# A change to a kernel

A Trainium2 kernel in Tile. Each change is traced through the code before it is run; then its result is given, and at the end why.

## The inputs

From the reference program:

~~~python
kernel_name = 'mk_macaron_d2_jaxref_r8_13ceb9'
~~~

The reference program's inputs, by name, type and shape:

~~~text
L0_attn_x: float32 [8, 256, 128]
L0_attn_w_qkv: float32 [384, 128]
L0_attn_b_qkv: float32 [384]
L0_attn_w_lepe: float32 [128, 1, 3]
L0_attn_b_lepe: float32 [128]
L0_ffn_router_w: float32 [64, 128]
L0_ffn_w_gate: float32 [64, 128, 96]
L0_ffn_w_up: float32 [64, 128, 96]
L0_ffn_w_down: float32 [64, 96, 128]
L0_ffn_ws_gate_up: float32 [128, 192]
L0_ffn_ws_down: float32 [96, 128]
L1_attn_Wq: float32 [128, 1024]
L1_attn_bq: float32 [1024]
L1_attn_Wk: float32 [128, 1024]
L1_attn_Wv: float32 [128, 1024]
L1_attn_Wproj: float32 [1024, 128]
L1_attn_bproj: float32 [128]
L1_attn_Wr: float32 [128, 160]
L1_attn_br: float32 [160]
L1_attn_b_nd: float32 [10, 128]
L1_ffn_Wg: float32 [128, 8]
L1_ffn_bg: float32 [8]
L1_ffn_W1: float32 [8, 128, 512]
L1_ffn_b1: float32 [8, 512]
L1_ffn_W2: float32 [8, 512, 128]
L1_ffn_b2: float32 [8, 128]
~~~

## The kernel

This version passes the check below. Parts that the changes do not touch are left out, as marked.

~~~python
import itertools
import math
from contextlib import ExitStack
import numpy as np
import concourse.bass as bass
import concourse.tile as tile
from concourse import mybir
from concourse._compat import with_exitstack
from concourse.masks import make_identity
F32 = mybir.dt.float32
I32 = mybir.dt.int32
AF = mybir.ActivationFunctionType
ALU = mybir.AluOpType
AX = mybir.AxisListType
PSUM = bass.MemoryType.PSUM
DRAM = bass.MemoryType.DRAM
P = 128
T = 2048
NT = T // P
C = 128
NB0 = 8
N0 = 256
# ... lines 23 to 28 left out
ZW = 512
LARGE = 12582912.0
XW = C + 2 * E0
H1 = 16
DQ = 64
NR = 10
MAXLEN = 128
NEG = -1000000000.0
# ... lines 37 to 43 stand in the diff
        self.turn = 0
        nc = self.nc
        self.const = ctx.enter_context(tc.tile_pool(name="const", bufs=1))
        const = self.const
        self.X = const.tile([P, NT, C], F32, name="X")
# ... lines 49 to 51 left out
        self.I = const.tile([P, P], F32, name="I")
        make_identity(nc, self.I)
        self.eps = const.tile([P, 1], F32, name="eps")
# ... lines 55 to 60 left out
    def layernorm(self, pool, psum, tag, xnT, keep=None):
# ... lines 62 to 68 left out
        rs = pool.tile([P, NT], F32, name="ln_rs")
        nc.scalar.activation(rs, mv[:, :, 1], AF.Sqrt, bias=self.eps)
        nc.vector.reciprocal(rs, rs)
        for q in range(4):
            ps = psum.tile([P, 512], F32, tag=tag, name="ln_ps")
# ... lines 74 to 81 left out
    def load_l0(self, pool):
# ... lines 83 to 102 left out
        w["zero"] = pool.tile([P, ZW], F32, name="zeros0")
# ... lines 104 to 129 left out
        w["same"] = pool.tile([P, 16], F32, name="w_same")
# ... lines 131 to 165 left out
    def _l0_ffn(self, s, rows, y8):
        nc, tc, w = self.nc, self.tc, self.w0
        big = s.enter_context(tc.tile_pool(name="f0_big", bufs=1))
# ... lines 169 to 173 left out
        psx = s.enter_context(tc.tile_pool(name="f0_psx", bufs=2, space=PSUM))
        NS = E0 // 4
        def gathered(n):
            G = pool.tile([P, 2, XW], F32, name="G", bufs=8)
# ... lines 178 to 186 left out
        def turned(n, G):
            pt = psx.tile([P, 2, P], F32, tag="pt", name="ptx")
            for k in range(2):
                nc.tensor.transpose(pt[:, k, :], G[:, k, 0:C], self.I)
            xb = pool.tile([P, 2 * P], F32, name="xb")
# ... lines 192 to 217 left out
        def hidden_T(h):
            pt = psx.tile([F0, 2, P], F32, tag="pth", name="pth")
# ... lines 220 to 224 left out
        def results(n, hT, wc, to):
            py = psx.tile([P, 2, C], F32, tag="py", name="py")
# ... lines 227 to 238 left out
            for k in range(2):
                i = nc.gpsimd.indirect_dma_start(
# ... lines 241 to 244 left out
                    bounds_check=K0 * T - 1,
# ... lines 246 to 248 left out
        def shared(b):
# ... lines 250 to 259 left out
            ps = psx.tile([P, 2, C], F32, tag="py", name="psh")
# ... lines 261 to 268 left out
        turn, hid, hidT = {}, {}, {}
        aside = None
        for n in range(NS + 3):
# ... lines 272 to 282 left out
            if n >= 3:
                _, wc, to = turn.pop(n - 3)
# ... lines 285 to 287 left out
    def l0_lists(self, s, xnT, toki, rows):
        nc, tc, w = self.nc, self.tc, self.w0
        big = s.enter_context(tc.tile_pool(name="l0_big", bufs=1))
# ... lines 291 to 298 left out
        rs = big.tile([P, NT], F32, name="rs")
# ... lines 300 to 303 left out
        upto = big.tile([P, NT, E0], F32, name="upto")
        psum = s.enter_context(tc.tile_pool(name="l0_ps", bufs=2, space=PSUM))
        acc = big.tile([P, 4, P], F32, name="acc")
        def quarter(q):
            cs = slice(4 * q, 4 * q + 4)
            full = [P, 4, E0]
            xg = pool.tile([P, 4, XW], F32, name="xg", bufs=3)
            pt = psum.tile([P, 512], F32, tag="pt", name="pt")
            for k in range(4):
                c = 4 * q + k
                nc.scalar.activation(
# ... lines 315 to 317 left out
                    bias=nb[:, c : c + 1],
# ... lines 319 to 324 left out
            pl = psum.tile(full, F32, tag="pg", name="pl")
# ... lines 326 to 331 left out
            pr = pool.tile(full, F32, name="pr", bufs=3)
# ... lines 333 to 340 left out
            sel = pool.tile(full, F32, name="sel", bufs=3)
# ... lines 342 to 372 left out
            at = pool.tile(full, F32, name="at")
# ... lines 374 to 404 left out
        self.in_turn([quarter(q) for q in range(4)])
        own = big.tile([P, 4, 8, 16], F32, name="own")
        sh = [P, 4, 8, 16]
# ... lines 408 to 413 left out
        pf = psum.tile([P, 512], F32, tag="pt", name="pf")
# ... lines 415 to 431 left out
    def _l0_attn(self, s, y8, y8_next, dr):
        nc, tc, w = self.nc, self.tc, self.w0
        big = s.enter_context(tc.tile_pool(name="a0_big", bufs=1))
        pool = s.enter_context(tc.tile_pool(name="a0", bufs=2))
        psum = s.enter_context(tc.tile_pool(name="a0_ps", bufs=1, space=PSUM))
        scale = 1.0 / math.sqrt(D0)
        def bank(name):
            return psum.tile([P, 512], F32, tag="ps", name=name, bufs=6)
        zero = big.tile([P, ZW], F32, name="zeros")
# ... lines 441 to 445 left out
        ys, lns, xns, xnT = {}, {}, {}, {}
        def load(c):
            ys[c] = pool.tile([P, K0 * C], F32, name="y8b")
# ... lines 449 to 455 left out
        def norm(b):
# ... lines 457 to 463 left out
            rs = pool.tile([P, 2], F32, name="ln_rs")
            nc.scalar.activation(rs, mv[:, :, 1], AF.Sqrt, bias=self.eps)
            lns[b] = mv, rs
        def normed(b):
            mv, rs = lns.pop(b)
            nc.vector.reciprocal(rs, rs)
            xs = self.X[:, 2 * b : 2 * b + 2, :]
            xn = pool.tile([P, 2, C], F32, name="ln_xn")
            for u in range(2):
                nc.vector.tensor_scalar(
                    xn[:, u, :], xs[:, u, :], mv[:, u, 0:1], rs[:, u : u + 1],
                    ALU.subtract, ALU.mult,
                )
            xns[b] = xn
        def normed_T(b):
            xn = xns.pop(b)
            ps = psum.tile([P, 512], F32, tag="pt", name="ln_ps")
# ... lines 481 to 484 left out
        NQ, NV = 2, 3
# ... lines 486 to 496 left out
        def heads_T(qk, which, name):
            dst = pool.tile([P, 4, N0], F32, name=name)
            for u in range(2):
                pt = bank("pth")
# ... lines 501 to 511 left out
        def project(b):
            v1 = V1[b % NV]
            f = pool.tile([P, 2, 3 * C], F32, name="qkv", bufs=1)
            for u in range(2):
                pq = bank("pq")
# ... lines 517 to 528 left out
        def rotate(b):
# ... lines 530 to 532 left out
            sh = [P, 2, 2 * H0, D0 // 2]
            r = Rs[b] = [pool.tile(sh, F32, name=f"rope{i}", bufs=1) for i in range(4)]
            for u in range(2):
                one = sh[:1] + sh[2:]
                cos, sin = (w["rope"][:, k, u, :].unsqueeze(1).to_broadcast(one) for k in range(2))
                x1, x2 = mv[:, u, :, :, 0], mv[:, u, :, :, 1]
                for i, (x, y) in enumerate(((x1, cos), (x2, sin), (x1, sin), (x2, cos))):
                    nc.gpsimd.tensor_tensor(r[i][:, u], x, y, ALU.mult)
        def place(b):
            qk, r = QK[b % NQ], Rs.pop(b)
# ... lines 543 to 546 left out
        def lepe(b):
            pv = psum.tile([P, 512], F32, tag="pt", name="pv")
# ... lines 549 to 565 left out
        def lepe_add(b):
            le, _ = les.pop(b)
            pl = psum.tile([P, 512], F32, tag="pt", name="pl")
# ... lines 569 to 574 left out
        def products(first, second):
            todo, out = [], {}
            for jj in range(2):
                if first is not None:
                    b, i = first
                    h, jp = 2 * i + jj, i % 2
                    ps = out[0, jj] = bank("ps1").rearrange("p (u n) -> p u n", u=2)
                    todo.append((ps, i // 2, 2 * jp + jj, QTs[b], KTs[b], None))
                if second is not None:
                    b, i = second
                    jp = 1 - i % 2
                    ps = out[1, jj] = bank("ps2").rearrange("p (u n) -> p u n", u=2)
# ... lines 587 to 602 left out
        def with_largest(b, g):
            qm = QMs[b, g] = pool.tile([P, N0], F32, name="QM", bufs=4)
            pt = psum.tile([P, 512], F32, tag="pt", name="ptm")
# ... lines 606 to 615 left out
                self._po = psum.tile([P, 2, N0], F32, tag="pa", name="po")
# ... lines 617 to 630 left out
        def finish(b):
            OT = OTs.pop(b)
            for u in range(2):
                pt = psum.tile([P, H0, 32], F32, tag=("pt", "pa")[u], name="ptb")
# ... lines 635 to 642 left out
                at = pool.tile([P, C], F32, name="at")
# ... lines 644 to 677 left out
        LAG = 4
# ... lines 679 to 733 left out
    def load_l1(self, pool):
# ... lines 735 to 754 left out
        w["ones"] = pool.tile([P, P], F32, name="w_ones")
# ... lines 756 to 767 left out
        def count(name, pattern, base, step, shape):
            w[name] = pool.tile(shape, F32, name=f"w_{name}")
            nc.gpsimd.iota(
                w[name],
                pattern,
                base=base,
# ... lines 774 to 790 stand in the diff
            w[key] = pool.tile([P, H1 * DQ], F32, name=f"w_{key}")
            nc.sync.dma_start(w[key], a[src])
            yield
        w["proj"] = pool.tile([P, H1 // 2, C], F32, name="w_proj")
        nc.sync.dma_start(w["proj"], a["L1_attn_Wproj"].rearrange("(k p) c -> p k c", p=P))
        yield
        w["bq"] = pool.tile([P, H1 // 2], F32, name="w_bq")
        nc.sync.dma_start(w["bq"], a["bq_t"])
        w["bproj"] = pool.tile([P, C], F32, name="w_bproj")
        nc.sync.dma_start(w["bproj"], a["L1_attn_bproj"].partition_broadcast(P))
        yield
        w["r"] = pool.tile([P, H1, NR], F32, name="w_r")
        nc.sync.dma_start(w["r"], a["L1_attn_Wr"].rearrange("c (h n) -> c h n", n=NR))
        w["rp"] = pool.tile([P, H1, 32], F32, name="w_rp")
        nc.gpsimd.memset(w["rp"], 0.0)
        nc.gpsimd.tensor_copy(w["rp"][:, :, 0:NR], w["r"])
        w["brp"] = pool.tile([P, 4], F32, name="w_brp")
        nc.gpsimd.memset(w["brp"], 0.0)
        w["bnd"] = pool.tile([P, MAXLEN], F32, name="w_bnd")
        nc.gpsimd.memset(w["bnd"], 0.0)
        for j in range(4):
            r = slice(32 * j, 32 * j + NR)
            yield
            nc.sync.dma_start(w["bnd"][r, :], a["b_nd_r"])
            for g in range(4):
                at = (4 * (g % 2) + j) * NR
                nc.sync.dma_start(
                    w["brp"][r, g : g + 1], a["br_t"][at : at + NR, g // 2 : g // 2 + 1]
                )
    def l1_fill(self, dr, neg, zero):
        nc = self.nc
        for row in dr["bias"]:
            for t in itertools.chain(*row):
                nc.sync.dma_start(
                    bass.AP(t.tensor, t.offset, [[2 * P, P], [2 * P * P, 4], [1, P]]),
# ... lines 826 to 843 stand in the diff
            y = pool.tile([P, G, K0, C], F32, name="y8g")
# ... lines 845 to 854 stand in the diff
            eng.tensor_tensor(X[:, 2:4], X[:, 2:4], y[:, 2:4, 0, :], ALU.add)
            nc.vector.tensor_tensor(X[:, 0:2], X[:, 0:2], ps, ALU.add)
        XS = pool.tile([P, G, XR], F32, name="XS")
        st = pool.tile([P, G, 6], F32, name="rt_st")
        mv = pool.tile([P, G, 2], F32, name="rt_mv")
        for g in range(G):
            nc.vector.bn_stats(st[:, g, :], X[:, g, :])
        for g in range(G):
            nc.vector.bn_aggr(mv[:, g, :], st[:, g, :])
        rs = pool.tile([P, G], F32, name="rt_rs")
        nc.scalar.activation(rs, mv[:, :, 1], AF.Sqrt, bias=self.eps)
        yield
        nc.vector.reciprocal(rs, rs)
# ... lines 868 to 874 stand in the diff
                nc.scalar.activation(
                    xn, X[:, g, :], AF.Identity, bias=nb[:, g : g + 1], scale=rs[:, g : g + 1]
                )
            else:
                nc.vector.tensor_scalar(
                    xn, X[:, g, :], mv[:, g, 0:1], rs[:, g : g + 1], ALU.subtract, ALU.mult
                )
            nc.tensor.transpose(pt[:, g * P : (g + 1) * P], xn, self.I)
# ... lines 883 to 889 stand in the diff
        nc.vector.tensor_tensor(lg, pl, w["bg"].unsqueeze(1).to_broadcast(full), ALU.add)
        m = pool.tile([P, G], F32, name="rt_m")
        nc.vector.tensor_reduce(m, lg, AX.X, ALU.max)
        pr = pool.tile(full, F32, name="rt_pr")
        nc.vector.tensor_tensor(pr, lg, m.unsqueeze(2).to_broadcast(full), ALU.subtract)
        nc.scalar.activation(pr, pr, AF.Exp)
        sh = [P, G, E1, E1]
        gt = pool.tile(sh, F32, name="rt_gt", bufs=1)
        eq = pool.tile(sh, F32, name="rt_eq", bufs=1)
        other = lg.unsqueeze(2).to_broadcast(sh)
        own = lg.unsqueeze(3).to_broadcast(sh)
        nc.vector.tensor_tensor(eq, other, own, ALU.is_equal)
        nc.vector.tensor_tensor(gt, other, own, ALU.is_gt)
        nc.vector.tensor_tensor(eq, eq, w["low"].unsqueeze(1).to_broadcast(sh), ALU.mult)
        nc.vector.tensor_tensor(gt, gt, eq, ALU.add)
        rank = pool.tile(full, F32, name="rt_rank")
        nc.vector.tensor_reduce(rank, gt, AX.X, ALU.add)
        sel = pool.tile(full, F32, name="rt_sel")
        nc.vector.tensor_scalar(sel, rank, 1.5, None, ALU.is_lt)
# ... lines 909 to 918 stand in the diff
        sm = pool.tile([P, G], F32, name="rt_sm")
        nc.vector.tensor_reduce(sm, pr, AX.X, ALU.add)
        nc.vector.tensor_tensor(pr, sel, pr, ALU.mult)
        nc.vector.tensor_reduce(m, pr, AX.X, ALU.add)
        nc.vector.scalar_tensor_tensor(m, sm, 1e-9, m, ALU.mult, ALU.add)
        nc.vector.reciprocal(m, m)
        nc.vector.scalar_tensor_tensor(
            XS[:, :, C : C + E1], pr, 0.5, m.unsqueeze(2).to_broadcast(full), ALU.mult, ALU.mult
        )
        nc.vector.tensor_tensor(
            XS[:, :, C + E1 : XR],
            rank,
            w["t2"][:, c0 : c0 + G].unsqueeze(2).to_broadcast(full),
            ALU.add,
        )
        one = pool.tile([P, G, 2, E1], F32, name="rt_one")
        for k in range(2):
            nc.vector.tensor_scalar(one[:, :, k, :], rank, float(k), None, ALU.is_equal)
        to = pool.tile(full, F32, name="rt_to")
        nc.vector.tensor_tensor(to, pf, w["row0"].unsqueeze(1).to_broadcast(full), ALU.add)
        nc.vector.tensor_tensor(
            one, one, to.unsqueeze(2).to_broadcast([P, G, 2, E1]), ALU.mult
        )
        at = pool.tile([P, G, 2], F32, name="rt_at")
        nc.vector.tensor_reduce(at, one, AX.X, ALU.add)
        ati = pool.tile([P, G, 2], I32, name="rt_ati")
        nc.vector.tensor_copy(ati, at)
# ... lines 946 to 966 stand in the diff
    def apart(self, inst, group):
# ... lines 968 to 982 stand in the diff
        nb = big.tile([P, E1], F32, name="nb")
        nc.vector.tensor_reduce(nb, nj, AX.X, ALU.add)
        ends = big.tile([P, E1], F32, name="ends")
        up = big.tile([P, E1, E1], F32, name="up")
        nc.vector.tensor_tensor(up, w["upto"], nb.unsqueeze(1).to_broadcast([P, E1, E1]), ALU.mult)
        nc.vector.tensor_reduce(ends, up, AX.X, ALU.add)
        past = big.tile([P, NBLK, E1 + 1], F32, name="past")
        nc.vector.memset(past[:, :, 0:1], 1.0)
        sh = [P, NBLK, E1]
        nc.vector.tensor_tensor(
            past[:, :, 1:],
            w["blk"].unsqueeze(2).to_broadcast(sh),
            ends.unsqueeze(1).to_broadcast(sh),
            ALU.is_ge,
        )
        tmp = big.tile(sh, F32, name="tmp")
        num = big.tile([P, 3, NBLK], F32, name="num")
        nc.vector.tensor_reduce(num[:, 0, :], past[:, :, 1:], AX.X, ALU.add)
        nc.vector.tensor_scalar(num[:, 0, :], num[:, 0, :], float(E1 - 1), None, ALU.min)
        nc.vector.tensor_tensor(tmp, past[:, :, 1:], nb.unsqueeze(1).to_broadcast(sh), ALU.mult)
        first = big.tile([P, NBLK], F32, name="first")
        nc.vector.tensor_reduce(first, tmp, AX.X, ALU.add)
        j = big.tile([P, NBLK], F32, name="j")
        nc.vector.tensor_tensor(j, w["blk"], first, ALU.subtract)
# ... lines 1007 to 1033 stand in the diff
                ints[0:1, which, i : i + k],
                engines=[engine],
                min_val=0,
                max_val=top,
                skip_runtime_bounds_check_because="counted from the blocks above, and clamped",
            )
            return vals
        SP, PE = mybir.EngineType.SP, mybir.EngineType.PE
        STEP = 8
        es, rs, ws = {}, {}, {}
        def weights(i):
# ... lines 1045 to 1051 stand in the diff
            )
            b1 = pool.tile([P, KF], F32, name="b1b", bufs=4)
            nc.sync.dma_start(
                b1, self.a["b1_t"][:, bass.ds(es[i], 1), :].rearrange("p e k -> p (e k)")
            )
# ... lines 1057 to 1066 stand in the diff
            own = pool.tile([P, 2, E1], F32, name="e_own")
            nc.vector.tensor_tensor(
                own,
                xb[:, C:XR].rearrange("p (k e) -> p k e", k=2),
                is_[:, i, :].unsqueeze(1).to_broadcast([P, 2, E1]),
                ALU.mult,
            )
            wv = pool.tile([P, 2], F32, name="e_wv", bufs=6)
            nc.vector.tensor_reduce(wv, own, AX.X, ALU.add)
            to = pool.tile([P, 1], I32, name="e_to", bufs=6)
            nc.vector.tensor_tensor(to, wv[:, 1:2], bad[:, i : i + 1], ALU.add)
# ... lines 1078 to 1103 stand in the diff
                    h[:, k, :],
                    w["2"][:, k * C :][:, bass.ds(ws[i], C)],
                    start=(k == 0),
                    stop=(k == KF - 1),
                )
# ... lines 1109 to 1122 stand in the diff
        last = None
        for i in range(NBLK + 1):
            if i + 3 < NBLK:
                ww[i + 3] = weights(i + 3)
                got[i + 3] = rows(i + 3)
            if i > 2:
                next(loads, None)
            if i + 1 < NBLK:
                tr[i + 1] = turned(i + 1, got.pop(i + 1))
            if i < NBLK:
                xT, wv, to = tr.pop(i)
                h = hidden(i, xT, *ww.pop(i))
# ... lines 1135 to 1175 stand in the diff
            X = self.X[:, 4 * q : 4 * q + 4, :]
            st = pool.tile([P, 4, 6], F32, name="ln_st")
            mv = pool.tile([P, 4, 2], F32, name="ln_mv")
            for k in range(4):
                nc.vector.bn_stats(st[:, k, :], X[:, k, :])
            for k in range(4):
                nc.vector.bn_aggr(mv[:, k, :], st[:, k, :])
            rs = pool.tile([P, 4], F32, name="ln_rs")
            nc.scalar.activation(rs, mv[:, :, 1], AF.Sqrt, bias=self.eps)
# ... lines 1185 to 1191 stand in the diff
                    xn, X[:, k, :], AF.Identity, bias=nb[:, k : k + 1], scale=rs[:, k : k + 1]
                )
                nc.tensor.transpose(ps[:, k * P : (k + 1) * P], xn, self.I)
            self.evac(0, xnT[:, q * 512 : (q + 1) * 512], ps)
# ... lines 1196 to 1202 stand in the diff
                            pr[32 * j : 32 * j + 32, i, :],
                            w["rp"][:, 4 * (2 * k + i) + j, :],
                            xnT[:, b * N0 : (b + 1) * N0],
                            start=True,
                            stop=True,
                        )
                gs = slice(2 * k, 2 * k + 2)
                nc.vector.tensor_tensor(
                    RT[:, gs, :], pr, w["brp"][:, gs].unsqueeze(2).to_broadcast([P, 2, N0]), ALU.add
# ... lines 1212 to 1219 stand in the diff
                        pg[j][:, g * P : (g + 1) * P],
                        RT[32 * j : 32 * j + 32, g, u * P : (u + 1) * P],
                        w["bnd"][32 * j : 32 * j + 32, :],
                        start=True,
                        stop=True,
                    )
            ESv = ES.rearrange("p (g j) d -> p j g d", j=4)
            for j in range(4):
                self.evac(j, ESv[:, j], pg[j].rearrange("p (g d) -> p g d", g=NQ))
            for g in range(NQ):
                t = gdram[b % 2][u][g]
                nc.sync.dma_start(
                    bass.AP(t.tensor, t.offset + P, [[2 * P, P], [2 * P * P, 4], [1, P]]),
                    ES[:, 4 * g : 4 * g + 4, :],
# ... lines 1234 to 1240 stand in the diff
                nc.sync.dma_start(
                    EX[:, :, cut],
                    bass.AP(t.tensor, at, [[2 * P - 1, P], [2 * P * P, 4], [1, (1 + u) * P]]),
                )
            return EX
        def queries(n):
            b, q = n // NQ, n % NQ
            xs = xnT[:, b * N0 : (b + 1) * N0]
# ... lines 1249 to 1255 stand in the diff
                        pq[:, i, :], w[key][:, hc * P : (hc + 1) * P], xs, start=True, stop=True
                    )
                if key == "k":
                    nc.scalar.copy(dst, pq)
                else:
                    for i in range(2):
                        hc = 2 * q + i
                        nc.vector.tensor_scalar(
                            dst[:, i, :], pq[:, i, :], w["bq"][:, hc : hc + 1], 0.125, ALU.add, ALU.mult
                        )
                out.append(dst)
            return out
        Vs = {}
        def values(n):
            b, u, m = n // 4, (n % 4) // 2, n % 2
# ... lines 1271 to 1277 stand in the diff
            self.evac(1, Vs[b][:, u, m * 512 : (m + 1) * 512], pv)
# ... lines 1279 to 1285 stand in the diff
                        out[2 * i + u, k] = ps[u][:, k * P : (1 + 2 * k) * P]
                        nc.tensor.matmul(
                            out[2 * i + u, k],
# ... lines 1289 to 1294 left out
        cuts = (slice(0, P), slice(P, 3 * P))
        def softmax(pss, EX):
# ... lines 1297 to 1299 left out
            for i in range(4):
                for k, cut in enumerate(cuts):
# ... lines 1302 to 1311 left out
                    nc.scalar.activation(
# ... lines 1313 to 1315 left out
                        bias=nm[:, i, k : k + 1],
# ... lines 1317 to 1319 left out
            for h in range(2):
                nc.vector.reciprocal(sm[:, 2 * h : 2 * h + 2, :], sm[:, 2 * h : 2 * h + 2, :])
                for i in (2 * h, 2 * h + 1):
                    for k, cut in enumerate(cuts):
                        eng = nc.vector if i % 2 else nc.gpsimd
                        eng.tensor_scalar(
                            L[:, i, cut], L[:, i, cut], sm[:, i, k : k + 1], None, ALU.mult
# ... lines 1327 to 1333 stand in the diff
                )
            self.evac(i, PT[:, i, :], pt[:, 0 : 3 * P])
        def weighted(n, PT, AT):
# ... lines 1337 to 1343 stand in the diff
                    nc.tensor.matmul(
                        pa[64 * u : 64 * u + 64, :],
                        V[:, 0, h * DQ : (h + 1) * DQ],
                        PT[:, 2 * i + u, 0:N0],
# ... lines 1348 to 1350 left out
                for u in range(2):
                    h = 2 * hc + u
                    nc.tensor.matmul(
                        pa[64 * u : 64 * u + 64, P:N0],
                        V[:, 1, h * DQ : (h + 1) * DQ],
                        PT[:, 2 * i + u, N0 : 3 * P],
                        start=False,
                        stop=True,
# ... lines 1359 to 1365 stand in the diff
                        pj[:, u, :],
                        AT[:, hc, u * P : (u + 1) * P],
                        w["proj"][:, hc, :],
                        start=(hc == 0),
                        stop=(hc == H1 // 2 - 1),
                    )
            xs = self.X[:, 2 * b : 2 * b + 2, :]
            o = pool.tile([P, 2, C], F32, name="o1")
            nc.vector.tensor_tensor(
# ... lines 1375 to 1397 stand in the diff
            m = n - LAG
            if n < N:
                pss = scores(*qk)
                if n + AHEAD < N:
                    EXs[n + AHEAD] = by_key(n + AHEAD)
# ... lines 1403 to 1407 left out
            if n < N:
                Ls[n] = softmax(pss, EXs.pop(n))
                if n + 1 < N:
                    qk = queries(n + 1)
# ... lines 1412 to 1414 left out
            if n + 2 < N:
                values(n + 2)
            if b + 2 < NB0:
                if q == 0:
                    RT = distances(b + 2)
                elif q < 3:
                    biases(b + 2, q - 1, RT)
            if m >= 0:
                if m % NQ == 0:
                    AT = pool.tile([P, H1 // 2, N0], F32, name="AT", bufs=1)
                weighted(m, PT, AT)
# ... lines 1426 to 1438 stand in the diff
    net = Net(ctx, tc, a, out)
    dram = ctx.enter_context(tc.tile_pool(name="dram", bufs=1, space=DRAM))
    rows = dram.tile([T + 1, XW], F32, name="rows")
    dr = {
        "bias": [
            [
                [dram.tile([4 * P, 2 * P], F32, name=f"bias{k}{u}{q}") for q in range(H1 // 4)]
                for u in range(2)
# ... lines 1447 to 1454 stand in the diff
        pool = s.enter_context(tc.tile_pool(name="w0", bufs=1))
        net.load_l0(pool)
        none = net.const.tile([1, XW], F32, name="none")
        nc.vector.memset(none, 0.0)
        nc.vector.memset(none[:, C + E0 :], 1.0e6)
        nc.scalar.dma_start(rows[T : T + 1, :], none)
        experts = net.load_experts(pool)
        for _ in itertools.chain(itertools.islice(experts, 2), net.clear(y8[0], net.w0["zero"]), experts):
            pass
# ... lines 1464 to 1478 stand in the diff
    "L1_attn_Wq", "L1_attn_Wk", "L1_attn_Wv", "L1_attn_Wproj", "L1_attn_bproj", "L1_attn_Wr",
    "L1_ffn_Wg", "L1_ffn_bg", "L1_ffn_W1", "L1_ffn_W2", "L1_ffn_b2",
]
def _rope_tables():
    div = np.exp(np.arange(0, D0, 2, dtype=np.float32) * np.float32(-np.log(10000.0) / D0))
    ang = np.arange(N0, dtype=np.float32)[:, None] * div.astype(np.float32)
    t = np.stack([np.cos(ang), np.sin(ang)]).astype(np.float32)
    return t.reshape(2, 2, P, D0 // 2).transpose(2, 0, 1, 3)
def kernel(**inputs):
# ... lines 1488 to 1491 left out
    arrays["router_t"] = inputs["L0_ffn_router_w"].T
# ... lines 1493 to 1511 left out
~~~

## The check

Each version is built for the chip and then run in the instruction-level simulator with its race detector on. The run must end, and the outputs must be finite and agree with the reference within bounds. A version can fail by a data race, a semaphore race, a deadlock, NaN or inf, wrong values, a read of memory that it has not written, or a refusal by the build. The simulator fills memory that was never written with NaN and refuses most reads of bytes that still belong to an earlier tile. Tile gives a tile its slot at its first write; tiles of one tag take their slots in the order in which the code first writes them, while other ready work may be reordered; a deadlock over slots is found when the kernel is built. The race detector takes semaphore waits and drains, with what follows from them, as order. Queue order serves between TensorE's matmuls and transposes, except in the row-tile case below; on another engine it does not order a compute instruction's write after an earlier compute instruction's read, whatever the distance. It also counts as data races, when nothing orders them, two engines on one PSUM bank and 32-partition quadrant, reads included; two matmuls from different row tiles of one tiling mode into one bank and quadrant; and two Pool instructions in which different Q7 cores both read or both write the same 16 partitions, the cores being counted from each operand's start partition. A wait on an engine's compute instruction covers its earlier compute instructions. Most reads of SBUF or PSUM bytes last written under another tensor's name are refused, padding included.

## Change 1, to the kernel above

~~~diff
--- before.py
+++ after.py
@@ -37,7 +37,8 @@
 E1 = 8
 FF = 512
 XR = C + 2 * E1
-NBLK = 2 * T // P + E1 - 1
+T2 = T // 2
+NBLK = 2 * T2 // P + E1 - 1
 class Net:
     def __init__(self, ctx, tc, a, out):
         self.tc, self.nc, self.a, self.out = tc, tc.nc, a, out
@@ -774,17 +775,20 @@
                 channel_multiplier=step,
                 allow_small_or_imprecise_dtypes=True,
             )
-        count("t2", [[2 * P, NT]], 0, 2, [P, NT])
-        count("row0", [[T, E1]], 0, 0, [P, E1])
-        count("tens", [[P, T // P]], 0, 0, [P, T // P])
+        count("t2", [[0, 2], [2 * P, NT // 2]], 0, 2, [P, NT])
+        count("row0", [[T2, E1]], 0, 0, [P, E1])
+        count("tens", [[P, T2 // P]], 0, 0, [P, T2 // P])
         count("blk", [[1, NBLK]], 0, 0, [P, NBLK])
         count("own", [[1, 1]], 0, 1, [P, 1])
         w["2"] = pool.tile([P, E1 * FF // P * C], F32, name="w_2")
-        nc.sync.dma_start(
-            w["2"].rearrange("p (e k c) -> p e k c", e=E1, k=FF // P),
-            a["L1_ffn_W2"].rearrange("e (k p) c -> p e k c", p=P),
+        w["none"] = pool.tile([P, E1], F32, name="w_none")
+        nc.gpsimd.memset(w["none"], 0.0)
+        self.w1 = w
+    def load_w2(self):
+        self.nc.sync.dma_start(
+            self.w1["2"].rearrange("p (e k c) -> p e k c", e=E1, k=FF // P),
+            self.a["L1_ffn_W2"].rearrange("e (k p) c -> p e k c", p=P),
         )
-        self.w1 = w
     def load_l1_attn(self, pool):
         nc, a, w = self.nc, self.a, self.w1
         for key, src in (("q", "L1_attn_Wq"), ("k", "L1_attn_Wk"), ("v", "L1_attn_Wv")):
@@ -826,18 +830,19 @@
                     neg.unsqueeze(1).to_broadcast([P, 4, P]),
                 )
                 yield
-        for e in range(E1):
-            nc.sync.dma_start(
-                dr["x1"][e * T : (e + 1) * T].rearrange("(k p) x -> p k x", p=P),
-                zero[:, 0:XR].unsqueeze(1).to_broadcast([P, T // P, XR]),
-            )
-            yield
-    def l1_begin(self, pool):
-        self.upto = pool.tile([P, E1], F32, name="upto1", bufs=2)
-        self.nc.vector.memset(self.upto, 0.0)
-    def l1_route(self, cs, pool, psum, ta, tb, dr, y8=None):
+        for x in dr["x1"]:
+            for e in range(E1 // 2):
+                nc.sync.dma_start(
+                    x[2 * e * T2 : 2 * (e + 1) * T2].rearrange("(k p) x -> p k x", p=P),
+                    zero[:, 0:XR].unsqueeze(1).to_broadcast([P, 2 * T2 // P, XR]),
+                )
+                yield
+    def l1_route(self, cs, pool, dr, y8=None):
         nc, tc, w = self.nc, self.tc, self.w1
         G, c0 = len(cs), cs[0]
+        half = c0 // (NT // 2)
+        if c0 % (NT // 2) == 0:
+            self.upto[half] = w["none"]
         full = [P, G, E1]
         X = self.X[:, c0 : c0 + G, :]
         if y8 is not None:
@@ -845,10 +850,12 @@
             yv = y8.rearrange("(c p k) d -> p c k d", p=P, k=K0)
             for g in range(G):
                 nc.sync.dma_start(y[:, g], yv[:, c0 + g])
-            ps = psum.tile([P, 2, C], F32, tag=ta, name="y8s")
+            if c0 + G == NT // 2:
+                self.load_w2()
+            ps = self.bank("ps", "y8s", [2, C])
             for k in range(K0):
                 nc.tensor.matmul(ps, self.I, y[:, 0:2, k, :], start=(k == 0), stop=(k == K0 - 1))
-            eng = nc.gpsimd if c0 else nc.vector
+            eng = nc.gpsimd if c0 == G else nc.vector
             for k in (4, 2, 1):
                 ys = y[:, 2:4, 0:k, :]
                 eng.tensor_tensor(ys, ys, y[:, 2:4, k : 2 * k, :], ALU.add)
@@ -868,7 +875,7 @@
         if y8 is not None:
             nb = pool.tile([P, G], F32, name="rt_nb")
             nc.vector.scalar_tensor_tensor(nb, mv[:, :, 0], -1.0, rs, ALU.mult, ALU.mult)
-        pt = psum.tile([P, 512], F32, tag=ta, name="rt_t")
+        pt = self.bank("pt", "rt_t")
         for g in range(G):
             xn = XS[:, g, 0:C]
             if y8 is not None:
@@ -883,7 +890,7 @@
         xT = pool.tile([P, G * P], F32, name="rt_xT")
         nc.scalar.copy(xT, pt[:, 0 : G * P])
         yield
-        pl = psum.tile([P, G, E1], F32, tag=tb, name="rt_l")
+        pl = self.bank("pa", "rt_l", [G, E1])
         for g in range(G):
             nc.tensor.matmul(pl[:, g, :], xT[:, g * P : (g + 1) * P], w["g"], start=True, stop=True)
         lg = pool.tile(full, F32, name="rt_lg")
@@ -909,10 +916,10 @@
         upto = pool.tile(full, F32, name="rt_upto")
         for g in range(G):
             nc.vector.tensor_tensor(
-                upto[:, g, :], upto[:, g - 1, :] if g else self.upto, sel[:, g, :], ALU.add
-            )
-        self.upto = upto[:, G - 1, :]
-        pf = psum.tile(full, F32, tag=tb, name="rt_f")
+                upto[:, g, :], upto[:, g - 1, :] if g else self.upto[half], sel[:, g, :], ALU.add
+            )
+        self.upto[half] = upto[:, G - 1, :]
+        pf = self.bank("pa", "rt_f", [G, E1])
         nc.tensor.matmul(pf, w["notless"], sel, start=True, stop=False)
         nc.tensor.matmul(pf, w["ones"], upto, start=False, stop=True)
         yield
@@ -946,21 +953,21 @@
         for g in range(G):
             for k in range(2):
                 i = nc.gpsimd.indirect_dma_start(
-                    out=dr["x1"][:, :],
+                    out=dr["x1"][half][:, :],
                     out_offset=bass.IndirectOffsetOnAxis(ap=ati[:, g, k : k + 1], axis=0),
                     in_=XS[:, g, :],
                     in_offset=None,
-                    bounds_check=E1 * T - 1,
+                    bounds_check=E1 * T2 - 1,
                     oob_is_err=False,
                 )
-                self.apart(i, "x1")
-        pw = psum.tile([P, 512], F32, tag=ta, name="rt_w")
+                self.apart(i, f"x1{half}")
+        pw = self.bank("pt", "rt_w")
         for g in range(G):
             nc.tensor.transpose(pw[0:E1, g * P : (g + 1) * P], XS[:, g, C : C + E1], self.I)
         wT = pool.tile([E1, G * P], F32, name="rt_wT")
         nc.scalar.copy(wT, pw[0:E1, 0 : G * P])
         yield
-        pb = psum.tile([P, G, C], F32, tag=tb, name="rt_b")
+        pb = self.bank("pa", "rt_b", [G, C])
         for g in range(G):
             nc.tensor.matmul(pb[:, g, :], wT[:, g * P : (g + 1) * P], w["b2"], start=True, stop=True)
         nc.vector.tensor_tensor(X, X, pb, ALU.add)
@@ -968,15 +975,15 @@
         key = f"{group}{self.turn}"
         self.tc.declare_no_dep(inst.ins, group=key, reason="rows are distinct")
         self.tc.add_to_no_dep_group(key, inst.ins)
-    def l1_tables(self, psum, tag):
+    def l1_tables(self, half):
         nc, w, big = self.nc, self.w1, self.tables
         KF = FF // P
-        pn = psum.tile([P, E1], F32, tag=tag, name="pn")
-        nc.tensor.matmul(pn, w["ones"], self.upto, start=True, stop=True)
+        pn = self.bank("pa", "pn", [E1])
+        nc.tensor.matmul(pn, w["ones"], self.upto[half], start=True, stop=True)
         n = big.tile([P, E1], F32, name="n")
         nc.vector.tensor_copy(n, pn)
-        nj = big.tile([P, E1, T // P], F32, name="nj")
-        sh = [P, E1, T // P]
+        nj = big.tile([P, E1, T2 // P], F32, name="nj")
+        sh = [P, E1, T2 // P]
         nc.vector.tensor_tensor(
             nj, n.unsqueeze(2).to_broadcast(sh), w["tens"].unsqueeze(1).to_broadcast(sh), ALU.is_gt
         )
@@ -1007,27 +1014,22 @@
         nc.vector.tensor_scalar(j, j, float(P), None, ALU.mult)
         nc.vector.tensor_scalar(num[:, 2, :], num[:, 0, :], float(KF * C), None, ALU.mult)
         nc.vector.scalar_tensor_tensor(
-            num[:, 1, :], num[:, 0, :], float(T), j, ALU.mult, ALU.add
+            num[:, 1, :], num[:, 0, :], float(T2), j, ALU.mult, ALU.add
         )
-        ints = big.tile([1, 3, NBLK], I32, name="ints")
+        ints = big.tile([1, 3, NBLK], I32, name=f"ints{half}")
         nc.vector.tensor_copy(ints, num[0:1])
-        is_ = big.tile(sh, F32, name="is_")
+        is_ = big.tile(sh, F32, name=f"is_{half}")
         nc.vector.tensor_tensor(is_, past[:, :, 0:E1], past[:, :, 1:], ALU.subtract)
-        bad = big.tile([P, NBLK], F32, name="bad")
+        bad = big.tile([P, NBLK], F32, name=f"bad{half}")
         nc.vector.tensor_tensor(tmp, is_, n.unsqueeze(1).to_broadcast(sh), ALU.mult)
         nc.vector.tensor_reduce(bad, tmp, AX.X, ALU.add)
         nc.vector.tensor_tensor(bad, bad, j, ALU.subtract)
         nc.vector.tensor_scalar(bad, bad, w["own"], 1.0e6, ALU.is_le, ALU.mult)
         return ints, is_, bad
-    def l1_experts(self, dr, tables, loads, out=None):
-        with ExitStack() as s:
-            self._l1_experts(s, dr, tables, loads, out)
-    def _l1_experts(self, s, dr, tables, loads, out):
+    def l1_experts(self, half, pool, dr, tables, loads, out=None):
         nc, w = self.nc, self.w1
         ints, is_, bad = tables
-        big = s.enter_context(self.tc.tile_pool(name="e1_big", bufs=1))
-        pool = s.enter_context(self.tc.tile_pool(name="e1", bufs=3))
-        psum = s.enter_context(self.tc.tile_pool(name="e1_ps", bufs=2, space=PSUM))
+        x1, y1 = dr["x1"][half], dr["y1"][half]
         KF = FF // P
         def numbers(which, engine, i, k, top):
             _, vals = nc.values_load_multi_w_load_instructions(
@@ -1045,7 +1047,7 @@
             if i % STEP == 0:
                 k = min(STEP, NBLK - i)
                 es.update(zip(range(i, i + k), numbers(0, SP, i, k, E1 - 1)))
-                rs.update(zip(range(i, i + k), numbers(1, SP, i, k, E1 * T - P)))
+                rs.update(zip(range(i, i + k), numbers(1, SP, i, k, E1 * T2 - P)))
             w1 = pool.tile([P, FF], F32, name="w1b", bufs=4)
             nc.sync.dma_start(
                 w1, self.a["L1_ffn_W1"][bass.ds(es[i], 1)].rearrange("e p f -> p (e f)")
@@ -1057,10 +1059,10 @@
             return w1, b1
         def rows(i):
             xb = pool.tile([P, XR], F32, name="xb", bufs=4)
-            nc.sync.dma_start(xb, dr["x1"][bass.ds(rs[i], P), :])
+            nc.sync.dma_start(xb, x1[bass.ds(rs[i], P), :])
             return xb
         def turned(i, xb):
-            pt = psum.tile([P, P], F32, tag="pt", name="e_t")
+            pt = self.bank("pt", "e_t", [P])
             nc.tensor.transpose(pt, xb[:, 0:C], self.I)
             xT = pool.tile([P, P], F32, name="e_xT")
             nc.scalar.copy(xT, pt)
@@ -1078,26 +1080,21 @@
             return xT, wv, to
         def hidden(i, xT, w1, b1):
             h = pool.tile([P, KF, P], F32, name="e_h")
-            for half in range(2):
-                ph = psum.tile([P, 2, P], F32, tag=f"ph{half}", name="e_ph")
-                for kk in range(2):
-                    k = 2 * half + kk
-                    nc.tensor.matmul(
-                        ph[:, kk, :], w1[:, k * P : (k + 1) * P], xT, start=True, stop=True
-                    )
-                for kk in range(2):
-                    k = 2 * half + kk
-                    bias = b1[:, k : k + 1]
-                    if half:
-                        nc.vector.tensor_scalar(h[:, k, :], ph[:, kk, :], bias, 0.0, ALU.add, ALU.max)
-                    else:
-                        nc.scalar.activation(h[:, k, :], ph[:, kk, :], AF.Relu, bias=bias)
+            ph = self.bank("ps", "e_ph", [KF, P])
+            for k in range(KF):
+                nc.tensor.matmul(ph[:, k, :], w1[:, k * P : (k + 1) * P], xT, start=True, stop=True)
+            for k in range(KF):
+                bias = b1[:, k : k + 1]
+                if k % 2:
+                    nc.vector.tensor_scalar(h[:, k, :], ph[:, k, :], bias, 0.0, ALU.add, ALU.max)
+                else:
+                    nc.scalar.activation(h[:, k, :], ph[:, k, :], AF.Relu, bias=bias)
             return h
         def second(i, h, wv, to):
             if i % STEP == 0:
                 k = min(STEP, NBLK - i)
                 ws.update(zip(range(i, i + k), numbers(2, PE, i, k, (E1 - 1) * KF * C)))
-            py = psum.tile([P, C], F32, tag="py", name="e_py")
+            py = self.bank("pa", "e_py", [C])
             for k in range(KF):
                 nc.tensor.matmul(
                     py,
@@ -1109,14 +1106,14 @@
             y = pool.tile([P, C], F32, name="e_y", bufs=4)
             nc.vector.tensor_scalar(y, py, wv[:, 0:1], None, ALU.mult)
             i = nc.gpsimd.indirect_dma_start(
-                out=dr["y1"][:, :],
+                out=y1[:, :],
                 out_offset=bass.IndirectOffsetOnAxis(ap=to, axis=0),
                 in_=y,
                 in_offset=None,
-                bounds_check=2 * T - 1,
+                bounds_check=2 * T2 - 1,
                 oob_is_err=False,
             )
-            self.apart(i, "y1")
+            self.apart(i, f"y1{half}")
         ww = {i: weights(i) for i in range(3)}
         got = {i: rows(i) for i in range(3)}
         tr = {0: turned(0, got.pop(0))}
@@ -1135,41 +1132,51 @@
             if last is not None:
                 second(*last)
             last = (i, h, wv, to)
-        ys = dr["y1"].rearrange("(c p k) d -> p c k d", p=P, k=2)
+        ys = y1.rearrange("(c p k) d -> p c k d", p=P, k=2)
         for q in range(4):
-            cs = slice(4 * q, 4 * q + 4)
-            yb = big.tile([P, 4, 2, C], F32, name="yb", bufs=4)
-            nc.sync.dma_start(yb, ys[:, cs])
+            cs = slice(8 * half + 2 * q, 8 * half + 2 * q + 2)
+            yb = pool.tile([P, 2, 2, C], F32, name="yb")
+            nc.sync.dma_start(yb, ys[:, 2 * q : 2 * q + 2])
             for k in range(2):
                 nc.vector.tensor_tensor(self.X[:, cs, :], self.X[:, cs, :], yb[:, :, k, :], ALU.add)
             if out is not None:
                 nc.scalar.dma_start(out[:, cs, :], self.X[:, cs, :])
-        self.turn += 1
-    def l1_ffn_route(self, dr, y8):
+    def bank(self, tag, name, shape=(512,)):
+        bufs = {"ps": 4, "pt": 2, "pa": 2}[tag]
+        return self.psum.tile([P, *shape], F32, tag=tag, name=name, bufs=bufs)
+    def l1(self, dr, y8, out):
+        tc = self.tc
         with ExitStack() as s:
-            pool = s.enter_context(self.tc.tile_pool(name="r1", bufs=4))
-            psum = s.enter_context(self.tc.tile_pool(name="r1_ps", bufs=4, space=PSUM))
-            groups = [
-                self.l1_route(range(4 * q, 4 * q + 4), pool, psum, "a", "b", dr, y8)
-                for q in range(4)
-            ]
-            self.in_turn(groups)
-            self.first_tables = self.l1_tables(psum, "a")
+            enter = s.enter_context
+            self.psum = enter(tc.tile_pool(name="l1_ps", bufs=1, space=PSUM))
+            self.load_l1(enter(tc.tile_pool(name="w1", bufs=1)))
+            self.tables = enter(tc.tile_pool(name="tables", bufs=1))
+            pool = enter(tc.tile_pool(name="e1", bufs=3))
+            self.upto = {}
+            with tc.tile_pool(name="r1", bufs=4) as routing:
+                tables = []
+                for half in range(2):
+                    cs = range(8 * half, 8 * half + 8, 4)
+                    self.in_turn([self.l1_route(range(c, c + 4), routing, dr, y8) for c in cs])
+                    tables.append(self.l1_tables(half))
+            loads = self.load_l1_attn(enter(tc.tile_pool(name="w1a", bufs=1)))
+            self.l1_experts(0, pool, dr, tables[0], loads)
+            self.turn += 1
+            with ExitStack() as s2:
+                tables = self.l1_attn(s2, dr, lambda: self.l1_experts(1, pool, dr, tables[1], loads))
+                for half in range(2):
+                    self.l1_experts(half, pool, dr, tables[half], loads, out)
     @staticmethod
     def in_turn(groups):
         for n in range(len(groups) + 8):
             for i, g in enumerate(groups):
                 if i <= n:
                     next(g, None)
-    def l1_attn(self, dr):
-        with ExitStack() as s:
-            self._l1_attn(s, dr)
-    def _l1_attn(self, s, dr):
+    def l1_attn(self, s, dr, others):
         nc, tc, w = self.nc, self.tc, self.w1
         gdram = dr["bias"]
         big = s.enter_context(tc.tile_pool(name="a1_big", bufs=1))
         pool = s.enter_context(tc.tile_pool(name="a1", bufs=2))
-        psum = s.enter_context(tc.tile_pool(name="a1_ps", bufs=2, space=PSUM))
         xnT = big.tile([P, T], F32, name="a1_xnT")
         NQ = H1 // 4
         def normed(q):
@@ -1185,7 +1192,7 @@
             nc.vector.reciprocal(rs, rs)
             nb = pool.tile([P, 4], F32, name="ln_nb")
             nc.vector.scalar_tensor_tensor(nb, mv[:, :, 0], -1.0, rs, ALU.mult, ALU.mult)
-            ps = psum.tile([P, 512], F32, tag="pt", name="ln_ps")
+            ps = self.bank("pt", "ln_ps")
             for k in range(4):
                 xn = pool.tile([P, C], F32, name="ln_xn", bufs=4)
                 nc.scalar.activation(
@@ -1196,7 +1203,7 @@
         def distances(b):
             RT = pool.tile([P, NQ, N0], F32, name="RT", bufs=2)
             for k in range(NQ // 2):
-                pr = psum.tile([P, 2, N0], F32, tag="pa", name="pr")
+                pr = self.bank("pa", "pr", [2, N0])
                 for i in range(2):
                     for j in range(4):
                         nc.tensor.matmul(
@@ -1212,8 +1219,8 @@
                 )
             return RT
         def biases(b, u, RT):
-            ES = pool.tile([P, H1, P], F32, name="ES", bufs=2)
-            pg = [psum.tile([P, 512], F32, tag="ps", name="pg", bufs=4) for _ in range(4)]
+            ES = pool.tile([P, H1, P], F32, name="ES", bufs=1)
+            pg = [self.bank("ps", "pg") for _ in range(4)]
             for g in range(NQ):
                 for j in range(4):
                     nc.tensor.matmul(
@@ -1234,7 +1241,7 @@
                 )
         def by_key(n):
             b, q = n // NQ, n % NQ
-            EX = pool.tile([P, 4, 3 * P], F32, name="EX", bufs=6)
+            EX = pool.tile([P, 4, 3 * P], F32, name="EX", bufs=4)
             for u, cut in ((0, slice(0, P)), (1, slice(P, 3 * P))):
                 t = gdram[b % 2][u][q]
                 at = t.offset + (2 - u) * P - 1
@@ -1249,7 +1256,7 @@
             out = []
             for key in ("q", "k"):
                 dst = pool.tile([P, 2, N0], F32, name=key.upper() + "T1")
-                pq = psum.tile([P, 2, N0], F32, tag="ps", name="pq1", bufs=4)
+                pq = self.bank("ps", "pq1", [2, N0])
                 for i in range(2):
                     hc = 2 * q + i
                     nc.tensor.matmul(
@@ -1271,7 +1278,7 @@
             if n % 4 == 0:
                 Vs[b] = pool.tile([P, 2, H1 * DQ], F32, name="V1")
             at = b * N0 + u * P
-            pv = psum.tile([P, 512], F32, tag="ps", name="pv1", bufs=4)
+            pv = self.bank("ps", "pv1")
             nc.tensor.matmul(
                 pv, xnT[:, at : at + P], w["v"][:, m * 512 : (m + 1) * 512], start=True, stop=True
             )
@@ -1279,7 +1286,7 @@
         def scores(QT, KT):
             out = {}
             for i in range(2):
-                ps = [psum.tile([P, 512], F32, tag="ps", name="ps_s", bufs=4) for _ in range(2)]
+                ps = [self.bank("ps", "ps_s") for _ in range(2)]
                 for k in range(2):
                     for u in range(2):
                         r = slice(64 * u, 64 * u + 64)
@@ -1327,7 +1334,7 @@
                         )
             return L
         def turned(i, L, PT):
-            pt = psum.tile([P, 512], F32, tag="pt", name="pt1")
+            pt = self.bank("pt", "pt1")
             for k in range(3):
                 nc.tensor.transpose(
                     pt[:, k * P : (k + 1) * P], L[:, i, k * P : (k + 1) * P], self.I
@@ -1337,7 +1344,7 @@
             b, q = n // NQ, n % NQ
             V = Vs[b]
             for i in range(2):
-                pa = psum.tile([P, N0], F32, tag="pa", name="pa1")
+                pa = self.bank("pa", "pa1", [N0])
                 hc = 2 * q + i
                 for u in range(2):
                     h = 2 * hc + u
@@ -1359,7 +1366,7 @@
                     )
                 nc.scalar.copy(AT[:, hc, :], pa)
         def output(b, AT):
-            pj = psum.tile([P, 2, C], F32, tag="pa", name="pj")
+            pj = self.bank("pa", "pj", [2, C])
             for u in range(2):
                 for hc in range(H1 // 2):
                     nc.tensor.matmul(
@@ -1375,23 +1382,25 @@
                 o, pj, w["bproj"].unsqueeze(1).to_broadcast([P, 2, C]), ALU.add
             )
             nc.gpsimd.tensor_tensor(xs, xs, o, ALU.add)
-        AHEAD = 5
+        AHEAD = 3
         LAG = 2
         N = NQ * NB0
-        for q in range(4):
+        normed(0)
+        for b in range(2):
+            RT = distances(b)
+            for u in range(2):
+                biases(b, u, RT)
+        EXs = {n: by_key(n) for n in range(AHEAD)}
+        qk = queries(0)
+        for n in range(2):
+            values(n)
+        normed(1)
+        others()
+        self.turn += 1
+        for q in range(2, 4):
             normed(q)
-            if q == 0:
-                for b in range(2):
-                    RT = distances(b)
-                    for u in range(2):
-                        biases(b, u, RT)
-                EXs = {n: by_key(n) for n in range(AHEAD)}
-                qk = queries(0)
-                for n in range(2):
-                    values(n)
         Ls = {}
         AT = None
-        self.l1_begin(self.const)
         routes = []
         for n in range(N + LAG):
             b, q = n // NQ, n % NQ
@@ -1426,13 +1435,15 @@
                 if m % NQ == NQ - 1:
                     c = 2 * (m // NQ)
                     output(m // NQ, AT)
-                    routes.append(self.l1_route(range(c, c + 2), pool, psum, "pt", "pa", dr))
+                    routes.append(self.l1_route(range(c, c + 2), pool, dr))
             for r in routes:
                 next(r, None)
+            if n == N // 2 + LAG + 5:
+                tables = [self.l1_tables(0)]
         for _ in range(8):
             for r in routes:
                 next(r, None)
-        self.second_tables = self.l1_tables(psum, "pt")
+        return tables + [self.l1_tables(1)]
 @with_exitstack
 def kernel_body(ctx: ExitStack, tc: tile.TileContext, a, out):
     nc = tc.nc
@@ -1447,8 +1458,8 @@
             ]
             for k in range(2)
         ],
-        "x1": dram.tile([E1 * T, XR], F32, name="x1"),
-        "y1": dram.tile([2 * T, C], F32, name="y1"),
+        "x1": [dram.tile([E1 * T2, XR], F32, name=f"x1{k}") for k in range(2)],
+        "y1": [dram.tile([2 * T2, C], F32, name=f"y1{k}") for k in range(2)],
     }
     y8 = [dram.tile([K0 * T, C], F32, name=f"y8{k}") for k in range(2)]
     with ExitStack() as s:
@@ -1464,15 +1475,7 @@
         net.l0_ffn(rows, y8[0])
         net.l0_attn(y8[0], y8[1], dr)
         net.l0_ffn(rows, y8[1])
-    with ExitStack() as s:
-        net.load_l1(s.enter_context(tc.tile_pool(name="w1", bufs=1)))
-        net.tables = s.enter_context(tc.tile_pool(name="tables", bufs=1))
-        net.l1_begin(net.const)
-        net.l1_ffn_route(dr, y8[1])
-        loads = net.load_l1_attn(s.enter_context(tc.tile_pool(name="w1a", bufs=1)))
-        net.l1_experts(dr, net.first_tables, loads)
-        net.l1_attn(dr)
-        net.l1_experts(dr, net.second_tables, loads, out.rearrange("b (u p) c -> p (b u) c", p=P))
+    net.l1(dr, y8[1], out.rearrange("b (u p) c -> p (b u) c", p=P))
 _INS = [
     "L0_attn_x", "L0_attn_b_qkv", "L0_attn_w_lepe", "L0_attn_b_lepe",
     "L0_ffn_w_gate", "L0_ffn_w_up", "L0_ffn_w_down", "L0_ffn_ws_gate_up", "L0_ffn_ws_down",
~~~

### Trace

1. The diff, in order.
 - `T2`, `NBLK`: 1024 and 23 (was 39).
 - `load_l1`: `t2` gets pattern `[[0, 2], [256, 8]]`; `row0` and `tens` use T2; new tile `w_none`; the `w["2"]` DMA moves to `load_w2`.
 - `l1_fill`: zeroes two x1 tensors.
 - `l1_route`: `self.upto[half]`, PSUM from `self.bank`, scatter into `x1[half]`.
 - `l1_tables(half)`: `ints`, `is_` and `bad` are named per half.
 - `l1_experts(half, pool, ...)`: no pools of its own; `e_ph` becomes one bank; output in 2-chunk pieces.
 - `bank`: ps 4, pt 2, pa 2. `l1` drives everything.
 - `l1_attn`: ES 2 to 1 buffers, EX 6 to 4, AHEAD 5 to 3; `others()` runs after `normed(1)`; `l1_tables(0)` runs at n = 23.
 - `kernel_body`: x1 and y1 become lists.

2. PSUM capacity. 4 + 2 + 2 = 8 banks. Largest shapes: `[KF, P]` = 4·128·4 = 2048 bytes, `[G, C]` 2048, `[2, N0]` 2048. Every tile fits one bank, and the L0 pools sit in a `with` that has ended before `net.l1`.

3. `w["none"]`: written by `nc.gpsimd.memset(w["none"], 0.0)`, first read by the `upto` add at g = 0. `w["2"]`: `load_w2` fires when `c0 + G == NT // 2`, that is c0 = 4, inside the `y8 is not None` branch. That happens once, before the first `second`.

4. Does the `t2` iota produce the right numbers? It has 2·8 = 16 elements per partition for a `[P, 16]` tile. Chunk c gives 256·(c mod 8) + 2p, at most 1792 + 254 = 2046. With rank 0 or 1 added the row reaches 2047, which is `2 * T2 - 1`. This equals `(c p k)` for y1 with c = 8. Whether the builder demands one pattern dim per tile dim is not shown; the counts agree.

5. x1 rows. `row0` is e·1024 and the count restarts per half, so an index is at most 1023 and the top row is 8191 = `E1 * T2 - 1`. `nj` compares n with 0, 128, ..., 896, giving ceil(n/128) up to 8. Each half has 2048 selections, hence at least 16 blocks and at most 23. A trailing block has j at most 6, start 7·1024 + 768 = 7936, end 8064, within 8192. Its `is_` is all zero, so `bad` is 1e6 and its scatter is dropped.

6. Are all x1 rows initialised? `x[2 * e * T2 : 2 * (e + 1) * T2]` for e = 0..3 covers 8192 rows; 2048 rows / 128 is the broadcast 16. Yields: 2·4 = 8, as before, so an iterator paced by them is unaffected.

7. `upto` order. In `in_turn`, the c = 0 group is one step ahead of c = 4, so `self.upto[0]` is set in its third step before c = 4 reads it. c = 8 resets only key 1. In attention, c = 0 resets key 0 on its first `next`.

8. Is `l1_tables(0)` at n = 23 too early? N = 32, LAG = 2, so `N // 2 + LAG + 5` = 23. Chunk pair c = 6 is appended at m = 15, n = 17. Its printed yields put the `upto` write in its third step, n = 19. Ready in time.

9. Could the `rt_upto` slot (a1, bufs 2) be lost first? c = 8 is appended at n = 21, third step n = 23, just before `l1_tables(0)`. The two slots hold c = 4 and c = 6; c = 4 has been read by c = 6 and is free. c = 6 stays until `pn` reads it. c = 10 needs that slot only at n = 27.

10. Tag "pa" at n = 23: c = 8 holds `rt_f` across a yield, and `pn` takes the other bank, freed by `nc.vector.tensor_copy(n, pn)`. At n = 24 each `pa1` is emptied by `nc.scalar.copy(AT[:, hc, :], pa)`, and the route's fourth step reads `pf`. No cycle. In the first phase, group 1 needs "pa" at its third step, when group 0 may still hold one `pf` at most; two banks suffice.

11. Tag "ps": `biases` fills four banks and evacuates them; `scores` takes four, read by `softmax`. `queries`, `values` and `e_ph` empty theirs within their own call. `e_t` and `e_py` also end before the next call, so running `others()` in the middle holds no bank across it.

12. `e_ph`: ScalarE reads k = 0, 2 and VectorE k = 1, 3 of one bank. The Trainium skill states that such reads collide unless ordered. All of them are on one PSUM tile, and Tile orders any pair of two engines on one bank of a tensor. The four matmuls are single groups with `start=True` on disjoint columns; clearing the bits keeps their data, per the PSUM page of the Trainium skill.

13. EX with 4 slots: at n, `by_key(n + 3)` comes while n, n+1, n+2 are live, four in all; n−1 went in `softmax`. Bias DRAM: keys 4b..4b+3 are read by n = 4b, `biases(b + 2, ...)` writes the same parity at 4b+1 and 4b+2, and key 4(b+2) is read at 4b+5. ES with one buffer only waits for its own stores.

14. `xnT` columns: `distances(0)`, `distances(1)`, `queries(0)`, `values(0..1)` use columns 0–511, made by `normed(0)`. `normed(1)` needs X chunks 4–7, finished by experts of half 0. Chunks 8–15 are normalised after `others()`. The lambda's `tables` is still the first list while `l1_attn` runs.

15. Weights for attention: `loads` has 9 yields, so 10 `next` calls finish it; experts(0) makes 24 − 3 = 21. `w["rp"]`, `w["bnd"]` and the rest exist before `distances(0)`.

16. Table slots, bufs 1: does the default tag follow the name? The passing `name=f"rope{i}", bufs=1` keeps four live tiles, so yes. `ints1`, `is_1`, `bad1` survive experts(0); the second `l1_tables(0)` overwrites only half-0 names whose readers are done. Shared `n`, `num`, `past` end inside each call.

17. `apart` keys: half plus `self.turn`. Turns are t for both routings and experts(0), t+1 for experts(1), t+2 for the second round. No key covers two rounds of one tensor.

18. SBUF. e1, about 26 KiB (w1b 8, e_h 6, yb 6, the rest small), now stays open during attention. ES gives back 8 KiB and EX 12 KiB. Net growth is some 6 KiB plus under 2 KiB of tables, minus shorter tables. L, PT and part of the constants are unseen, so no total can be formed; a rough sum lies near 195 of 208 KiB.

19. Weighing. No data, order, slot or index fault follows from the printed lines. The riskiest new access is `pn` reading the c = 6 `upto` at n = 23, closed by the c = 4 slot being free for c = 8. What remains uncertain is the SBUF total and the two-dim iota pattern, both build refusals if they bite. The forecast is a pass.

Verdict before the run: it passes the check (chance of passing: 81 in 100).

### Result

The version passed the check. It also gave the right result on a Trainium2 chip.

## Why change 1 passed

A near version deadlocked:

~~~text
DeadlockException: Deadlock detected!
Tile past_12384 (needed by I-12385, InstMemset from kernel.py::997) is waiting for a slot of tag 'past' (without tag= or offset=, a tile's tag is its name) of pool 'tables' (bufs=1); all of that tag's slots are held by past_12348.
Tile rt_upto_11682 (needed by I-11683, InstTensorTensor from kernel.py::918) is waiting for a slot of tag 'rt_upto' (without tag= or offset=, a tile's tag is its name) of pool 'a1' (bufs=2); all of that tag's slots are held by rt_upto_10667, rt_upto_11214.
[cut]
~~~

From that version to this one:

~~~diff
--- before.py
+++ after.py
@@ -1439,8 +1439,10 @@
             for r in routes:
                 next(r, None)
+            if n == N // 2 + LAG + 5:
+                tables = [self.l1_tables(0)]
         for _ in range(8):
             for r in routes:
                 next(r, None)
-        return [self.l1_tables(half) for half in range(2)]
+        return tables + [self.l1_tables(1)]
 @with_exitstack
 def kernel_body(ctx: ExitStack, tc: tile.TileContext, a, out):
~~~

The easiest break is tag `rt_upto` in pool `a1`, which has two slots. `self.upto[half] = upto[:, G - 1, :]` keeps the c = 6 tile alive until the `pn` matmul in `l1_tables(0)` reads it. c = 8 can take the slot of c = 4, but c = 10 must take the slot of c = 6. c = 10 is appended at n = 25 and writes its `rt_upto` at n = 27. `if n == N // 2 + LAG + 5:` places the `pn` read at n = 23, four trips earlier.

The near version made both `l1_tables` calls after the loop. Its message has `rt_upto_11682` waiting while `rt_upto_10667` and `rt_upto_11214` hold both slots: likely c = 10 waiting on c = 6 and c = 8. The c = 6 slot frees only after `pn`. That tile shares the two-bank tag "pa" with the `rt_f` tiles of c = 10 and c = 12, which come first in the code; each can take a bank with its first matmul, on `sel`, and cannot give it back before its second, which needs the blocked sums, so the wait closes on itself (likely, since the message is cut). `past_12384` waiting on `past_12348` fits: the second table call waits for the first, whose memset of `past` needs no input and took the slot, but which cannot finish without `pn`.

The rule that tiles of one tag are first written in code order comes from the stated behaviour of Tile; the message confirms the slot wait.

The trace in hindsight. The forecast was right. Step 9 decided it: c = 6 keeps its slot until `pn` reads it, and c = 10 needs that slot only at n = 27. The recount agrees: c = 6 writes at n = 19, c = 8 at n = 23, c = 10 at n = 27. Step 10 clears the other half of the cycle, tag "pa". Step 19 closes its risk with the c = 4 slot going to c = 8, which is only half of it; the early `pn` read before c = 10 is what the near version lacked. Step 18's total of about 195 KiB was a guess over left-out lines, and step 4 left the two-dim iota open; the passing build and run show that the memory fits and that the iota is right, not what the total is.

To carry over. When a routing pass keeps the last tile of one half for a later reader, count the slots of its tag and check that this reader stands in the code before the write that must reuse the kept slot. Check too that the reader's own tags do not queue it behind that write.
